# A change to a kernel

A Trainium2 kernel in Tile. Each change is traced through the code before it is run; then its result is given, and at the end why.

## The reference

~~~python
import numpy as np
import jax
import jax.numpy as jnp
def _softmax(x, axis=-1):
    return jax.nn.softmax(x, axis=axis)
def _gelu(x):
    return jax.nn.gelu(x, approximate=True)
def _silu(x):
    return jax.nn.silu(x)
def _sigmoid(x):
    return jax.nn.sigmoid(x)
def _layernorm(x, axis=-1, eps=1e-5):
    m = jnp.mean(x, axis=axis, keepdims=True)
    v = jnp.var(x, axis=axis, keepdims=True)
    return (x - m) / jnp.sqrt(v + eps)
def _scatter_add(tgt, idx, src, axis=0):
    return tgt.at[idx].add(src)
def _segment_sum(src, seg, n):
    return jax.ops.segment_sum(src, seg, n)
kernel_name = 'mk_conv_preact_d2_conv_nchw384_e232f1'
def setup_inputs(seed: int = 0):
    np.random.seed(seed)
    _w = jnp.asarray
    def _rec_inputs():
        import jax
        import jax.numpy as jnp
        _gk = jax.random.key(seed)
        x = -0.0001538 + 1 * jax.random.normal(jax.random.fold_in(_gk, 1), (16, 384, 32, 32), jnp.float32)
        return x
    x = _rec_inputs()
    def _L0_conv_setup():
        import jax, jax.numpy as jnp
        import numpy as np
        B, C, H, W = (16, 384, 32, 32)
        NUM_HEADS = 8
        HEAD_DIM = C // NUM_HEADS
        SCALE = HEAD_DIM ** (-0.5)
        key = jax.random.key(seed)
        k0, k1, k2, k3 = jax.random.split(key, 4)
        s = 0.02
        return {'x': jax.random.normal(k0, (B, C, H, W), dtype=jnp.float32), 'w_qkv': jax.random.normal(k1, (3 * C, C), dtype=jnp.float32) * s, 'w_proj': jax.random.normal(k2, (C, C), dtype=jnp.float32) * s, 'b_proj': jax.random.normal(k3, (C,), dtype=jnp.float32) * s}
    _L0_conv_all = _L0_conv_setup()
    _L0_conv_in = {k: v for k, v in _L0_conv_all.items() if k in ('w_qkv', 'w_proj', 'b_proj', )}
    del _L0_conv_all
    def _L1_conv_setup():
        import jax, jax.numpy as jnp
        import numpy as np
        STRIDE = 1
        PAD = 3
        def _dwconv(x, w, stride, pad):
            C = x.shape[1]
            return jax.lax.conv_general_dilated(x, w, window_strides=(stride, stride), padding=[(pad, pad), (pad, pad)], dimension_numbers=('NCHW', 'OIHW', 'NCHW'), feature_group_count=C)
        key = jax.random.key(seed)
        k1, k2 = jax.random.split(key)
        x = jax.random.normal(k1, (16, 384, 64, 64), dtype=jnp.float32)
        k_sz = 7
        fan_out = 1 * k_sz * k_sz
        std = np.sqrt(2.0 / fan_out).astype(np.float32)
        weight = jax.random.normal(k2, (384, 1, k_sz, k_sz), dtype=jnp.float32) * std
        return {'x': x, 'weight': weight}
    _L1_conv_all = _L1_conv_setup()
    _L1_conv_in = {k: v for k, v in _L1_conv_all.items() if k in ('weight', )}
    del _L1_conv_all
    return {
        "x": x,
        "L0_conv_w_qkv": _L0_conv_in["w_qkv"],
        "L0_conv_w_proj": _L0_conv_in["w_proj"],
        "L0_conv_b_proj": _L0_conv_in["b_proj"],
        "L1_conv_weight": _L1_conv_in["weight"],
    }
def reference(x, L0_conv_w_qkv, L0_conv_w_proj, L0_conv_b_proj, L1_conv_weight):
    import jax
    import jax.numpy as jnp
    def _L0_conv_ref(x, w_qkv, w_proj, b_proj):
        import jax, jax.numpy as jnp
        import numpy as np
        B, C, H, W = (16, 384, 32, 32)
        NUM_HEADS = 8
        HEAD_DIM = C // NUM_HEADS
        SCALE = HEAD_DIM ** (-0.5)
        b, c, h, w = x.shape
        n = h * w
        xt = x.reshape(b, c, n).transpose(0, 2, 1)
        qkv = jnp.einsum('bnc,oc->bno', xt, w_qkv)
        qkv = qkv.reshape(b, n, 3, NUM_HEADS, HEAD_DIM).transpose(2, 0, 3, 1, 4)
        q, k, v = (qkv[0], qkv[1], qkv[2])
        attn = jnp.einsum('bhnd,bhmd->bhnm', q, k) * SCALE
        attn = jax.nn.softmax(attn, axis=-1)
        out = jnp.einsum('bhnm,bhmd->bhnd', attn, v)
        out = out.transpose(0, 2, 1, 3).reshape(b, n, c)
        out = jnp.einsum('bnc,oc->bno', out, w_proj) + b_proj
        return out.transpose(0, 2, 1).reshape(b, c, h, w)
    def _L1_conv_ref(x, weight):
        import jax, jax.numpy as jnp
        import numpy as np
        STRIDE = 1
        PAD = 3
        def _dwconv(x, w, stride, pad):
            C = x.shape[1]
            return jax.lax.conv_general_dilated(x, w, window_strides=(stride, stride), padding=[(pad, pad), (pad, pad)], dimension_numbers=('NCHW', 'OIHW', 'NCHW'), feature_group_count=C)
        w_sym = (weight + jnp.rot90(weight, k=1, axes=(2, 3)) + jnp.rot90(weight, k=2, axes=(2, 3)) + jnp.rot90(weight, k=3, axes=(2, 3))) * 0.25
        return _dwconv(x, w_sym, STRIDE, PAD)
    def _gn(v, G=32, eps=1e-5):
        B_, C_, H_, W_ = v.shape
        g = v.reshape(B_, G, C_ // G, H_, W_)
        m = jnp.mean(g, axis=(2, 3, 4), keepdims=True)
        s = jnp.var(g, axis=(2, 3, 4), keepdims=True)
        return ((g - m) / jnp.sqrt(s + eps)).reshape(v.shape)
    def _ln_c(v, eps=1e-6):
        m = jnp.mean(v, axis=1, keepdims=True)
        s = jnp.var(v, axis=1, keepdims=True)
        return (v - m) / jnp.sqrt(s + eps)
    def _ln_t(v, eps=1e-5):
        m = jnp.mean(v, axis=-1, keepdims=True)
        s = jnp.var(v, axis=-1, keepdims=True)
        return (v - m) / jnp.sqrt(s + eps)
    def _to_tokens(v):
        B_, C_, H_, W_ = v.shape
        return v.reshape(B_, C_, H_ * W_).transpose(0, 2, 1)
    def _from_tokens(t, like):
        B_, C_, H_, W_ = like.shape
        return t.transpose(0, 2, 1).reshape(B_, C_, H_, W_)
    x = x + _L0_conv_ref(_gn(x), L0_conv_w_qkv, L0_conv_w_proj, L0_conv_b_proj)
    x = x + _L1_conv_ref(_gn(x), L1_conv_weight)
    return x
~~~

## The kernel

This version passes the check below.

~~~python
import heapq
from collections import deque
from contextlib import ExitStack
import concourse.bass as bass
import concourse.tile as tile
from concourse import mybir
from concourse.masks import make_identity
from concourse._compat import with_exitstack
F32 = mybir.dt.float32
I32 = mybir.dt.int32
AF = mybir.ActivationFunctionType
ALU = mybir.AluOpType
AX = mybir.AxisListType
P = 128
HEADS = 8
GROUPS = 32
EPS = 1e-5
SUM_LOW, SUM_HIGH = 1e-20, 1e20
def head_rows(C):
    D = C // HEADS
    rows = []
    for t in range(3):
        for j in range(2):
            rows += [(2 * t + j) * D + d for d in range(D)]
            rows += [(6 + j) * D + 16 * t + d for d in range(16)]
    return rows
@with_exitstack
def kernel_body(
    ctx: ExitStack,
    tc: tile.TileContext,
    x: bass.AP,
    w_qk_t: bass.AP,
    w_v_t: bass.AP,
    w_proj_t: bass.AP,
    b_proj: bass.AP,
    w_conv: bass.AP,
    out: bass.AP,
):
    nc = tc.nc
    B, C, H, W = x.shape
    N = H * W
    NK = C // P
    D = C // HEADS
    NP = HEADS // 2
    NT = N // P
    HALF = N // 2
    KS = w_conv.shape[2]
    PAD = KS // 2
    SCALE = D ** (-0.5)
    U = NP * B
    PER = C // GROUPS
    SC = 2 * N // P
    VW = HEADS * (D + 1) + 64 - (D + 1)
    TAPS = sorted(
        ((i - PAD, j - PAD) for i in range(KS) for j in range(KS)), key=lambda t: t != (0, 0)
    )
    consts = ctx.enter_context(tc.tile_pool(name="consts", bufs=1))
    again = consts.tile([1, 1], I32, name="again")
    wsym = consts.tile([P, NK, KS, KS], F32, name="wsym")
    with tc.tile_pool(name="wcpool", bufs=1) as wcpool:
        wc = wcpool.tile([P, NK, KS, KS], F32, name="wc")
        nc.gpsimd.dma_start(
            wc.rearrange("p k i j -> p k (i j)"),
            w_conv.rearrange("(k p) o i j -> p k (o i j)", p=P),
        )
        w90 = wcpool.tile([P, NK, KS, KS], F32, name="w90")
        nc.vector.tensor_tensor(
            w90, wc, wc[:, :, :, ::-1].rearrange("p k a b -> p k b a"), ALU.add
        )
        nc.vector.tensor_tensor(wc, w90, w90[:, :, ::-1, ::-1], ALU.add)
        nc.vector.tensor_scalar(wsym, wc, 0.25, None, ALU.mult)
    def run(general):
        tag = "g" if general else "f"
        with ExitStack() as stack:
            if not general:
                stack.enter_context(tc.manual_schedule())
            def pool(name, bufs, **kw):
                return stack.enter_context(tc.tile_pool(name=f"{name}_{tag}", bufs=bufs, **kw))
            wpool = pool("wpool", 1)
            xpool = pool("xpool", 1)
            rpool = pool("rpool", 6)
            npool = pool("npool", 6)
            qkpool = pool("qkpool", 5)
            epool = pool("epool", 6)
            opool = pool("opool", 6)
            tpool = pool("tpool", 2)
            small = pool("small", 2)
            ddram = pool("ddram", 3, space=bass.MemoryType.DRAM)
            ps_s = pool("ps_s", 3, space=bass.MemoryType.PSUM)
            ps_o = pool("ps_o", 2, space=bass.MemoryType.PSUM)
            def psum(name):
                return ps_s.tile([P, 2, HALF], F32, tag="s", name=name)
            xns, x1s, qks, os_, accs, es, xn1s = {}, {}, {}, {}, {}, {}, {}
            def flat(t):
                return t.rearrange("p h n -> p (h n)")
            def halves(t):
                return t.rearrange("p (h n) -> p h n", h=2)
            def load_x(b):
                xns[b] = xpool.tile([P, NK, N], F32, tag="x", name=f"x_{b}")
                for k in range(NK):
                    nc.sync.dma_start(
                        xns[b][:, k, :], x[b, k * P : (k + 1) * P].rearrange("p h w -> p (h w)")
                    )
            load_x(0)
            wqk = wpool.tile([P, NK, 2, NK, P], F32, name="wqk")
            nc.sync.dma_start(
                wqk.rearrange("p k s t c -> p k (s t c)"), w_qk_t.rearrange("(k p) c -> p k c", p=P)
            )
            wv = wpool.tile([P, NK, C], F32, name="wv")
            nc.sync.dma_start(wv, w_v_t.rearrange("(k p) c -> p k c", p=P))
            wp = wpool.tile([P, NK, C], F32, name="wp")
            nc.sync.dma_start(wp, w_proj_t.rearrange("(k p) c -> p k c", p=P))
            bp = wpool.tile([P, NK], F32, name="bp")
            with nc.allow_non_contiguous_dma(reason="one small vector"):
                nc.sync.dma_start(bp, b_proj.rearrange("(k p) -> p k", p=P))
            mhalf = wpool.tile([GROUPS, 1], F32, name="mhalf")
            nc.gpsimd.memset(mhalf, -0.5)
            sums = wpool.tile([P, U, SC], F32, name="sums")
            vs = []
            for i in range(2):
                t = wpool.tile([P, NT, VW], F32, name=f"v_{i}")
                nc.gpsimd.memset(t, 1.0)
                vs.append(t)
            ident = wpool.tile([P, P], F32, name="ident")
            make_identity(nc, ident)
            class Stats:
                def __init__(self, name):
                    self.name = name
                    self.bs = small.tile([P, NK, 12], F32, tag="bs", name=f"bs_{name}")
                def channels(self, src, k):
                    for h in range(2):
                        nc.vector.bn_stats(
                            self.bs[:, k, 6 * h : 6 * h + 6], src[:, h * HALF : (h + 1) * HALF]
                        )
                def gather(self):
                    ch_d = ddram.tile([C, 12], F32, tag="ch", name=f"ch_{self.name}")
                    nc.gpsimd.dma_start(ch_d.rearrange("(k p) s -> p k s", p=P), self.bs)
                    self.gs = small.tile([GROUPS, PER * 12], F32, tag="gs", name=f"gs_{self.name}")
                    nc.gpsimd.dma_start(self.gs, ch_d.rearrange("(g e) s -> g (e s)", e=PER))
                def groups(self):
                    mv = small.tile([GROUPS, 2], F32, tag="mv", name=f"mv_{self.name}")
                    nc.vector.bn_aggr(mv, self.gs)
                    ve = small.tile([GROUPS, 1], F32, tag="ve", name=f"ve_{self.name}")
                    nc.gpsimd.tensor_scalar(ve, mv[:, 1:2], EPS, None, ALU.add)
                    af = small.tile([GROUPS, 2], F32, tag="af", name=f"af_{self.name}")
                    nc.gpsimd.tensor_tensor(af[:, 0:1], ve, mhalf, ALU.pow)
                    nc.gpsimd.tensor_tensor(af[:, 1:2], mv[:, 0:1], af[:, 0:1], ALU.mult)
                    nc.gpsimd.tensor_scalar(af[:, 1:2], af[:, 1:2], -1.0, None, ALU.mult)
                    gr_d = ddram.tile([GROUPS, PER, 2], F32, tag="gr", name=f"gr_{self.name}")
                    nc.gpsimd.dma_start(
                        gr_d, af.unsqueeze(1).to_broadcast([GROUPS, PER, 2])
                    )
                    self.sc = small.tile([P, NK, 2], F32, tag="sc", name=f"sc_{self.name}")
                    nc.gpsimd.dma_start(
                        self.sc, gr_d.rearrange("g e s -> (g e) s").rearrange("(k p) s -> p k s", p=P)
                    )
                def apply(self, dst, src, k):
                    nc.scalar.activation(
                        dst,
                        src,
                        AF.Identity,
                        bias=self.sc[:, k, 1:2],
                        scale=self.sc[:, k, 0:1],
                    )
                def apply_aside(self, dst, src, k):
                    nc.gpsimd.tensor_scalar(
                        dst, src, self.sc[:, k, 0:1], self.sc[:, k, 1:2], ALU.mult, ALU.add
                    )
            def qk_step(b, t, s):
                u = NP * b + t
                if s == 0:
                    qks[u] = qkpool.tile([P, 2, N], F32, tag="qk", name=f"qk_{u}")
                ps = psum(f"ps_qk_{u}_{s}")
                for k in range(NK):
                    for h in range(2):
                        nc.tensor.matmul(
                            ps[:, h, :],
                            lhsT=wqk[:, k, s, t, :],
                            rhs=xns[b][:, k, h * HALF : (h + 1) * HALF],
                            start=(k == 0),
                            stop=(k == NK - 1),
                        )
                nc.scalar.copy(halves(qks[u][:, s, :]), ps)
            def qk_rest(b):
                u = NP * b + NK
                qks[u] = qkpool.tile([P, 2, N], F32, tag="qk", name=f"qk_{u}")
                for t in range(NK):
                    for j in range(2):
                        r = 64 * j
                        nc.sync.dma_start(
                            qks[u][r + 16 * t : r + 16 * t + 16],
                            qks[NP * b + t][r + D : r + 64],
                        )
            def v_step(b, t2):
                ps = psum(f"ps_v_{b}_{t2}")
                for j in range(2):
                    t = 2 * t2 + j
                    for k in range(NK):
                        nc.tensor.matmul(
                            ps[:, j, 0:C],
                            lhsT=xns[b][:, k, t * P : (t + 1) * P],
                            rhs=wv[:, k, :],
                            start=(k == 0),
                            stop=(k == NK - 1),
                        )
                for j in range(2):
                    dst = vs[b % 2][:, 2 * t2 + j, 0 : HEADS * (D + 1)]
                    nc.scalar.copy(
                        dst.rearrange("p (h d) -> p h d", d=D + 1)[:, :, 0:D],
                        ps[:, j, 0:C].rearrange("p (h d) -> p h d", d=D),
                    )
            def v_of(u, i, j):
                b, p = divmod(u, NP)
                c = (2 * p + j) * (D + 1)
                return vs[b % 2][:, i, c : c + 64]
            def s_step(n):
                u, h, i = n // (2 * NT), n // NT % 2, n % NT
                ps = psum(f"ps_s_{n}")
                for j in range(2):
                    r = slice(64 * j, 64 * j + D)
                    nc.tensor.matmul(
                        ps[:, j, :],
                        lhsT=qks[u][r, 1, i * P : (i + 1) * P],
                        rhs=qks[u][r, 0, h * HALF : (h + 1) * HALF],
                        start=True,
                        stop=True,
                    )
                es[n] = epool.tile([P, 2, HALF], F32, tag="e", name=f"e_{n}")
                nc.scalar.activation(es[n], ps, AF.Exp, scale=SCALE)
            def av_step(n):
                u, h, i = n // (2 * NT), n // NT % 2, n % NT
                if i == 0:
                    accs[u, h] = ps_o.tile([P, HALF], F32, tag="acc", name=f"acc_{u}_{h}")
                e = es.pop(n)
                for j in range(2):
                    nc.tensor.matmul(
                        accs[u, h][64 * j : 64 * j + 64, :],
                        lhsT=v_of(u, i, j),
                        rhs=e[:, j, :],
                        start=(i == 0),
                        stop=(i == NT - 1),
                    )
            def take(u, h):
                if h == 0:
                    os_[u] = opool.tile([P, N], F32, tag="o", name=f"o_{u}")
                nc.scalar.copy(os_[u][:, h * HALF : (h + 1) * HALF], accs.pop((u, h)))
            def sums_out(u):
                sum_d = ddram.tile([2, N], F32, tag="sum", name=f"sum_{u}")
                for j in range(2):
                    r = 64 * j + D
                    nc.sync.dma_start(sum_d[j : j + 1, :], os_[u][r : r + 1, :])
                nc.sync.dma_start(sums[:, u, :], sum_d.rearrange("j (p c) -> (j p) c", c=SC))
            invs = {}
            def invert(u):
                rec = small.tile([P, SC], F32, tag="rec", name=f"rec_{u}")
                nc.vector.reciprocal(rec, sums[:, u, :])
                inv_d = ddram.tile([2, N], F32, tag="inv", name=f"inv_{u}")
                nc.sync.dma_start(inv_d.rearrange("j (p c) -> (j p) c", c=SC), rec)
                invs[u] = tpool.tile([P, N], F32, tag="t", name=f"inv_{u}")
                for j in range(2):
                    nc.sync.dma_start(
                        invs[u][64 * j : 64 * j + 64, :], inv_d[j : j + 1, :].to_broadcast([64, N])
                    )
            def divide(u):
                b, p = divmod(u, NP)
                nc.vector.tensor_tensor(os_[u], os_[u], invs.pop(u), ALU.mult)
                if p == NP - 1:
                    for t in range(NK):
                        for j in range(2):
                            r = 64 * j
                            nc.sync.dma_start(
                                os_[NP * b + t][r + D : r + 64, :],
                                os_[u][r + 16 * t : r + 16 * t + 16, :],
                            )
            def proj_step(b, o):
                ps = psum(f"ps_proj_{b}_{o}")
                for t in range(NK):
                    for h in range(2):
                        nc.tensor.matmul(
                            ps[:, h, :],
                            lhsT=wp[:, t, o * P : (o + 1) * P],
                            rhs=os_[NP * b + t][:, h * HALF : (h + 1) * HALF],
                            start=(t == 0),
                            stop=(t == NK - 1),
                        )
                x1s[b, o] = rpool.tile([P, N], F32, tag="x1", name=f"x1_{b}_{o}")
                nc.scalar.activation(halves(x1s[b, o]), ps, AF.Identity, bias=bp[:, o : o + 1])
                nc.gpsimd.dma_start(
                    x1s[b, o],
                    x[b, o * P : (o + 1) * P].rearrange("p h w -> p (h w)"),
                    accum_op=ALU.add,
                )
            def region(d):
                return slice(max(0, -d), H - max(0, d)), slice(max(0, d), H - max(0, -d))
            def conv_begin(st, b, k):
                xn1s[b, k] = npool.tile([P, N], F32, tag="xn1", name=f"xn1_{b}_{k}")
                st.apply_aside(xn1s[b, k], x1s[b, k], k)
            def conv_tap(b, k, dy, dx):
                (oy, iy), (ox, ix) = region(dy), region(dx)
                acc = x1s[b, k].rearrange("p (h w) -> p h w", w=W)[:, oy, ox]
                nc.vector.scalar_tensor_tensor(
                    acc,
                    xn1s[b, k].rearrange("p (h w) -> p h w", w=W)[:, iy, ix],
                    wsym[:, k, dy + PAD, dx + PAD : dx + PAD + 1],
                    acc,
                    ALU.mult,
                    ALU.add,
                )
            def conv_end(b, k):
                nc.gpsimd.dma_start(
                    out[b, k * P : (k + 1) * P].rearrange("p h w -> p (h w)"), x1s.pop((b, k))
                )
            DM = 2 * N // P
            diags = []
            def diagonal(k, n):
                if n % DM == 0:
                    diags.append(flat(qkpool.tile([P, 2, N], F32, tag="qk", name=f"diag_{n}")))
                dy, dx = TAPS[n]
                nc.scalar.mul(
                    diags[-1][:, n % DM * P : (n % DM + 1) * P],
                    ident,
                    wsym[:, k, dy + PAD, dx + PAD : dx + PAD + 1],
                )
            def conv_on_pe(b, k):
                HH = H // 2
                ps = psum(f"ps_conv_{b}_{k}")
                img = xn1s[b, k].rearrange("p (h w) -> p h w", w=W)
                for h in range(2):
                    for n, (dy, dx) in enumerate(TAPS):
                        _, (ox, ix) = region(dy), region(dx)
                        lo = max(h * HH, -dy)
                        hi = min((h + 1) * HH, H - dy)
                        nc.tensor.matmul(
                            ps[:, h, :].rearrange("p (y x) -> p y x", x=W)[
                                :, lo - h * HH : hi - h * HH, ox
                            ],
                            lhsT=diags[n // DM][:, n % DM * P : (n % DM + 1) * P],
                            rhs=img[:, lo + dy : hi + dy, ix],
                            start=(n == 0),
                            stop=(n == len(TAPS) - 1),
                        )
                nc.vector.tensor_tensor(halves(x1s[b, k]), ps, halves(x1s[b, k]), ALU.add)
                conv_end(b, k)
            def exact_step(u, i):
                if i == 0:
                    os_[u] = opool.tile([P, N], F32, tag="o", name=f"o_{u}")
                for j in range(2):
                    r = slice(64 * j, 64 * j + D)
                    ps = psum(f"ps_s_{u}_{i}_{j}")
                    for k in range(2):
                        nc.tensor.matmul(
                            ps[:, k, :],
                            lhsT=qks[u][r, 0, i * P : (i + 1) * P],
                            rhs=qks[u][r, 1, k * HALF : (k + 1) * HALF],
                            start=True,
                            stop=True,
                        )
                    mx = small.tile([P, 1], F32, tag="mx", name=f"mx_{u}_{i}_{j}")
                    nc.vector.tensor_reduce(mx, ps, AX.XY, ALU.max)
                    nc.vector.tensor_scalar(mx, mx, -SCALE, None, ALU.mult)
                    e = epool.tile([P, 2, HALF], F32, tag="e", name=f"e_{u}_{i}_{j}")
                    nc.scalar.activation(e, ps, AF.Exp, bias=mx, scale=SCALE)
                    pt = psum(f"ps_t_{u}_{i}_{j}")
                    for k in range(NT):
                        c = slice(k * P, (k + 1) * P)
                        nc.tensor.transpose(flat(pt)[:, c], flat(e)[:, c], ident)
                    et = epool.tile([P, 2, HALF], F32, tag="e", name=f"et_{u}_{i}_{j}")
                    nc.vector.tensor_copy(et, pt)
                    pa = psum(f"ps_a_{u}_{i}_{j}")
                    rows = slice(64 * j, 64 * j + 64)
                    for k in range(NT):
                        nc.tensor.matmul(
                            pa[rows, 0, 0:P],
                            lhsT=v_of(u, k, j),
                            rhs=flat(et)[:, k * P : (k + 1) * P],
                            start=(k == 0),
                            stop=(k == NT - 1),
                        )
                    nc.scalar.copy(os_[u][rows, i * P : (i + 1) * P], pa[rows, 0, 0:P])
            if general:
                for b in range(B):
                    if b:
                        load_x(b)
                    st = Stats(f"x_{b}")
                    for k in range(NK):
                        st.channels(xns[b][:, k, :], k)
                    st.gather()
                    st.groups()
                    for k in range(NK):
                        st.apply(xns[b][:, k, :], xns[b][:, k, :], k)
                    for t in range(NK):
                        for s in range(2):
                            qk_step(b, t, s)
                    qk_rest(b)
                    for t2 in range(NT // 2):
                        v_step(b, t2)
                    for u in range(NP * b, NP * b + NP):
                        for i in range(NT):
                            exact_step(u, i)
                        sums_out(u)
                        invert(u)
                        divide(u)
                    st = Stats(f"x1_{b}")
                    for o in range(NK):
                        proj_step(b, o)
                        st.channels(x1s[b, o], o)
                    st.gather()
                    st.groups()
                    for k in range(NK):
                        conv_begin(st, b, k)
                        for dy, dx in TAPS:
                            conv_tap(b, k, dy, dx)
                        conv_end(b, k)
                return
            US_STEP, US_TURN, US_QK, US_V, US_PROJ = 1.716, 0.353, 5.3, 4.0, 5.3
            clock, vclock = 0.0, 0.0
            later, count = [], 0
            chains, active = deque(), []
            NS = U * 2 * NT
            GS = 4
            PER_B = 2 * NT * NP
            def now():
                return max(clock, vclock)
            def after(wait, cost, f):
                nonlocal count
                count += 1
                heapq.heappush(later, (now() + wait, count, cost, f))
            def us_tap(dy, dx):
                return ((H - abs(dy)) * (W - abs(dx)) + (130 if len(active) > 1 else 270)) / 940
            def tap():
                while len(active) < NK and chains:
                    active.append([*chains.popleft(), 0])
                if not active:
                    return 0.0
                c = active.pop(0)
                b, k, n = c
                conv_tap(b, k, *TAPS[n])
                c[2] += 1
                took = us_tap(*TAPS[n])
                if c[2] < len(TAPS):
                    active.append(c)
                else:
                    conv_end(b, k)
                return took
            def catch_up(to):
                nonlocal vclock
                while vclock < to:
                    if later and later[0][0] <= vclock:
                        _, _, cost, f = heapq.heappop(later)
                        vclock += cost
                        f()
                        continue
                    took = tap()
                    if took:
                        vclock += took
                    else:
                        vclock = min([to] + [t[0] for t in later[:1]])
            chunks, proj = deque(), deque()
            ready = {}
            x1_stats = {}
            last = (B - 1, NK - 1)
            def issue(c):
                nonlocal clock
                kind, b, i = c
                if kind == "qk":
                    qk_step(b, *divmod(i, 2))
                    clock += US_QK
                elif kind == "rest":
                    qk_rest(b)
                else:
                    v_step(b, i)
                    clock += US_V
                    if i == NT // 2 - 1 and b + 1 < B:
                        begin_x(b + 1)
            def project(b):
                nonlocal clock
                for o in range(NK):
                    proj_step(b, o)
                    clock += US_PROJ
                    after(8.0, 1.3, lambda o=o: x1_part(b, o))
            def x1_part(b, k):
                if k == 0:
                    x1_stats[b] = Stats(f"x1_{b}")
                st = x1_stats[b]
                st.channels(x1s[b, k], k)
                if k == NK - 1:
                    st.gather()
                    after(7.0, 0.8, lambda: x1_groups(b, st))
            def x1_groups(b, st):
                st.groups()
                after(9.0, 0.0, lambda: x1_chains(b, st))
            def x1_chains(b, st):
                order = range(NK) if b != last[0] else range(NK - 1, -1, -1)
                for k in order:
                    conv_begin(st, b, k)
                if b == last[0]:
                    conv_on_pe(*last)
                after(
                    6.0, 0.0, lambda: chains.extend((b, k) for k in range(NK) if (b, k) != last)
                )
            def begin_x(b):
                load_x(b)
                after(10.0, 3.8, lambda: x_channels(b))
            def x_channels(b):
                st = Stats(f"x_{b}")
                for k in range(NK):
                    st.channels(xns[b][:, k, :], k)
                st.gather()
                after(12.0, 0.8, lambda: x_groups(b, st))
            def x_groups(b, st):
                st.groups()
                after(35.0, 0.0, lambda: x_apply(b, st))
            def x_apply(b, st):
                for k in range(NK):
                    st.apply(xns[b][:, k, :], xns[b][:, k, :], k)
                ready[b] = now() + 6.0
            def finish(u):
                sums_out(u)
                after(7.0, 0.3, lambda: finish2(u))
            def finish2(u):
                invert(u)
                after(9.5, 1.3, lambda: finish3(u))
            def finish3(u):
                b, p = divmod(u, NP)
                divide(u)
                if p == NP - 1:
                    proj.append((now() + 4.0, b))
            def queue(b):
                chunks.extend(("qk", b, i) for i in range(4))
                chunks.extend(("v", b, i) for i in range(2))
                chunks.extend(("qk", b, i) for i in range(4, 6))
                chunks.extend(("v", b, i) for i in range(2, 4))
                chunks.append(("rest", b, 0))
            st = Stats("x_0")
            for k in range(NK):
                st.channels(xns[0][:, k, :], k)
            st.gather()
            st.groups()
            for k in range(NK):
                st.apply(xns[0][:, k, :], xns[0][:, k, :], k)
            ready[0] = 0.0
            queue(0)
            while chunks:
                issue(chunks.popleft())
            vclock = clock
            credit = 0.0
            for n0 in range(0, NS, GS):
                b, r = divmod(n0, PER_B)
                if r == 0:
                    while chunks:
                        issue(chunks.popleft())
                    if b + 1 < B:
                        queue(b + 1)
                for n in range(n0, n0 + GS):
                    s_step(n)
                for n in range(n0, n0 + GS):
                    av_step(n)
                    u, h, i = n // (2 * NT), n // NT % 2, n % NT
                    if i == NT - 1:
                        take(u, h)
                        if h == 1:
                            finish(u)
                clock += GS * US_STEP + US_TURN
                credit = min(credit + 12.0 * GS / PER_B, 2.0)
                if proj and proj[0][0] <= clock:
                    project(proj.popleft()[1])
                elif credit >= 2:
                    while chunks and credit >= 1:
                        kind, cb, i = chunks[0]
                        first = {"qk": 2 * NT * (i // 2), "v": 0, "rest": 2 * NT * 3}[kind]
                        if ready.get(cb, 1e9) > clock or r + GS < first:
                            break
                        issue(chunks.popleft())
                        credit -= 1
                catch_up(clock)
                if b == last[0] and r >= PER_B // 4:
                    for n in range(len(TAPS)):
                        if n // 5 == (r - PER_B // 4) // GS:
                            diagonal(last[1], n)
            while later or proj or chains or active:
                if proj:
                    clock = max(clock, proj[0][0])
                    project(proj.popleft()[1])
                else:
                    clock = now() + 1.0
                catch_up(clock)
            lim = small.tile([P, 2], F32, tag="lim", name="lim")
            every = sums.rearrange("p u c -> p (u c)")
            nc.vector.tensor_reduce(lim[:, 0:1], every, AX.X, ALU.max)
            nc.vector.tensor_reduce(lim[:, 1:2], every, AX.X, ALU.min)
            nc.vector.tensor_scalar(lim[:, 0:1], lim[:, 0:1], SUM_HIGH, None, ALU.is_le)
            nc.vector.tensor_scalar(lim[:, 1:2], lim[:, 1:2], SUM_LOW, None, ALU.is_ge)
            ones = small.tile([P, 1], F32, tag="ones", name="ones")
            nc.vector.memset(ones, 1.0)
            ps = psum("ps_again")
            nc.tensor.matmul(ps[0:1, 0, 0:2], lhsT=ones, rhs=lim, start=True, stop=True)
            good = small.tile([1, 1], F32, tag="good", name="good")
            nc.vector.tensor_reduce(good, ps[0:1, 0, 0:2], AX.X, ALU.add)
            nc.vector.tensor_scalar(again, good, -1.0, 2.0 * P, ALU.mult, ALU.add)
    run(False)
    redo = nc.values_load(again[0:1, 0:1], min_val=0, max_val=2 * P)
    with tc.If(redo > 0):
        run(True)
def kernel(x, L0_conv_w_qkv, L0_conv_w_proj, L0_conv_b_proj, L1_conv_weight):
    import numpy as np
    import concourse.bacc as bacc
    from concourse.bass_utils import run_bass_kernel_spmd
    C = x.shape[1]
    rows = np.array(head_rows(C))
    w_qkv = np.asarray(L0_conv_w_qkv)
    arrays = {
        "x": np.ascontiguousarray(x),
        "w_qk_t": np.ascontiguousarray(w_qkv[np.concatenate([rows, C + rows])].T),
        "w_v_t": np.ascontiguousarray(w_qkv[2 * C :].T),
        "w_proj_t": np.ascontiguousarray(np.asarray(L0_conv_w_proj).T[rows]),
        "b_proj": np.ascontiguousarray(L0_conv_b_proj),
        "w_conv": np.ascontiguousarray(L1_conv_weight),
    }
    nc = bacc.Bacc("TRN2", target_bir_lowering=False, num_devices=1)
    args = [
        nc.dram_tensor(f"in_{name}", a.shape, mybir.dt.from_np(a.dtype), kind="ExternalInput").ap()
        for name, a in arrays.items()
    ]
    out = nc.dram_tensor("out", tuple(x.shape), F32, kind="ExternalOutput").ap()
    with tile.TileContext(nc) as tc:
        kernel_body(tc, *args, out)
    r = run_bass_kernel_spmd(nc, [{f"in_{name}": a for name, a in arrays.items()}], core_ids=[0])
    return r.results[0]["out"]
~~~

## The check

Each version is built for the chip and then run in the instruction-level simulator with its race detector on. The run must end, and the outputs must be finite and agree with the reference within bounds. A version can fail by a data race, a semaphore race, a deadlock, NaN or inf, wrong values, a read of memory that it has not written, or a refusal by the build. The simulator fills memory that was never written with NaN and refuses most reads of bytes that still belong to an earlier tile. Tile gives a tile its slot at its first write; tiles of one tag take their slots in the order in which the code first writes them, while other ready work may be reordered; a deadlock over slots is found when the kernel is built.

## Change 1, to the kernel above

~~~diff
--- before.py
+++ after.py
@@ -86,11 +86,15 @@
             tpool = pool("tpool", 2)
             small = pool("small", 2)
             ddram = pool("ddram", 3, space=bass.MemoryType.DRAM)
+            dconv = pool("dconv", 1, space=bass.MemoryType.DRAM)
             ps_s = pool("ps_s", 3, space=bass.MemoryType.PSUM)
             ps_o = pool("ps_o", 2, space=bass.MemoryType.PSUM)
             def psum(name):
                 return ps_s.tile([P, 2, HALF], F32, tag="s", name=name)
             xns, x1s, qks, os_, accs, es, xn1s = {}, {}, {}, {}, {}, {}, {}
+            xds, shs, pss, mats = {}, {}, {}, {}
+            PE_K = [NK - 1, NK - 2]
+            PE_TILES = [(b, k) for b in (B - 2, B - 1) for k in PE_K]
             def flat(t):
                 return t.rearrange("p h n -> p (h n)")
             def halves(t):
@@ -123,6 +127,8 @@
                 vs.append(t)
             ident = wpool.tile([P, P], F32, name="ident")
             make_identity(nc, ident)
+            eye = wpool.tile([P, P // 4], F32, name="eye")
+            wsh = wpool.tile([P, 2, 4, 2, KS], F32, name="wsh")
             class Stats:
                 def __init__(self, name):
                     self.name = name
@@ -154,17 +160,18 @@
                     nc.gpsimd.dma_start(
                         self.sc, gr_d.rearrange("g e s -> (g e) s").rearrange("(k p) s -> p k s", p=P)
                     )
-                def apply(self, dst, src, k):
+                def apply(self, dst, src, k, engine=None):
+                    if engine is not None:
+                        engine.tensor_scalar(
+                            dst, src, self.sc[:, k, 0:1], self.sc[:, k, 1:2], ALU.mult, ALU.add
+                        )
+                        return
                     nc.scalar.activation(
                         dst,
                         src,
                         AF.Identity,
                         bias=self.sc[:, k, 1:2],
                         scale=self.sc[:, k, 0:1],
-                    )
-                def apply_aside(self, dst, src, k):
-                    nc.gpsimd.tensor_scalar(
-                        dst, src, self.sc[:, k, 0:1], self.sc[:, k, 1:2], ALU.mult, ALU.add
                     )
             def qk_step(b, t, s):
                 u = NP * b + t
@@ -290,13 +297,13 @@
                     x[b, o * P : (o + 1) * P].rearrange("p h w -> p (h w)"),
                     accum_op=ALU.add,
                 )
-            def region(d):
-                return slice(max(0, -d), H - max(0, d)), slice(max(0, d), H - max(0, -d))
-            def conv_begin(st, b, k):
+            def region(*ds):
+                return [(slice(max(0, -d), H - max(0, d)), slice(max(0, d), H - max(0, -d))) for d in ds]
+            def conv_begin(st, b, k, engine):
                 xn1s[b, k] = npool.tile([P, N], F32, tag="xn1", name=f"xn1_{b}_{k}")
-                st.apply_aside(xn1s[b, k], x1s[b, k], k)
+                st.apply(xn1s[b, k], x1s[b, k], k, engine)
             def conv_tap(b, k, dy, dx):
-                (oy, iy), (ox, ix) = region(dy), region(dx)
+                (oy, iy), (ox, ix) = region(dy, dx)
                 acc = x1s[b, k].rearrange("p (h w) -> p h w", w=W)[:, oy, ox]
                 nc.vector.scalar_tensor_tensor(
                     acc,
@@ -310,36 +317,96 @@
                 nc.gpsimd.dma_start(
                     out[b, k * P : (k + 1) * P].rearrange("p h w -> p (h w)"), x1s.pop((b, k))
                 )
-            DM = 2 * N // P
-            diags = []
-            def diagonal(k, n):
-                if n % DM == 0:
-                    diags.append(flat(qkpool.tile([P, 2, N], F32, tag="qk", name=f"diag_{n}")))
-                dy, dx = TAPS[n]
-                nc.scalar.mul(
-                    diags[-1][:, n % DM * P : (n % DM + 1) * P],
-                    ident,
-                    wsym[:, k, dy + PAD, dx + PAD : dx + PAD + 1],
+            SH, CH = 4, P // 4
+            ROWS = H // 2 + 4
+            XROWS = H + 2 * PAD + 1
+            XW = XROWS * W
+            def conv_prepare():
+                w_d = dconv.tile([C, 2 * SH * KS], F32, tag="w", name="w_d")
+                zero = tpool.tile([P, N], F32, tag="t", name="zero")[:, 0 : SH * W]
+                nc.gpsimd.memset(zero, 0.0)
+                w_rows = w_d.rearrange("(k p) t -> p k t", p=P)
+                with nc.allow_non_contiguous_dma(reason="small, once"):
+                    nc.gpsimd.dma_start(
+                        w_rows[:, :, 0 : KS * KS], wsym.rearrange("p k i j -> p k (i j)")
+                    )
+                    nc.gpsimd.dma_start(
+                        w_rows[:, :, KS * KS :],
+                        zero[:, 0 : NK * KS].rearrange("p (k t) -> p k t", k=NK),
+                    )
+                    for n, k in enumerate(PE_K):
+                        for q in range(2 * SH):
+                            nc.gpsimd.dma_start(
+                                wsh[CH * (q % SH) : CH * (q % SH + 1), n, :, q // SH, :],
+                                bass.AP(
+                                    w_d.tensor,
+                                    w_d.offset + (k * P * 2 * SH + q) * KS,
+                                    [[2 * SH * KS, CH], [CH * 2 * SH * KS, SH], [1, KS]],
+                                ),
+                            )
+                for bk in PE_TILES:
+                    xds[bk] = dconv.tile([P, XW], F32, tag=f"x_{len(xds)}", name=f"xd_{len(xds)}")
+                    nc.gpsimd.dma_start(xds[bk][:, 0 : PAD * W], zero[:, 0 : PAD * W])
+                    nc.gpsimd.dma_start(xds[bk][:, (PAD + H) * W :], zero)
+                for q in range(SH):
+                    src = ident[:, CH * q : CH * (q + 1)]
+                    if q == 0:
+                        nc.gpsimd.tensor_copy(eye, src)
+                    else:
+                        nc.gpsimd.tensor_tensor(eye, eye, src, ALU.add)
+            def conv_matrices(n, dst):
+                dst = dst[:, 0 : SH * 2 * KS * CH].rearrange("p (i t c) -> p i t c", i=SH, c=CH)
+                for i in range(SH):
+                    nc.vector.tensor_tensor(
+                        dst[:, i],
+                        eye.unsqueeze(1).to_broadcast([P, 2 * KS, CH]),
+                        wsh[:, n, i].rearrange("p b d -> p (b d)").unsqueeze(2).to_broadcast(
+                            [P, 2 * KS, CH]
+                        ),
+                        ALU.mult,
+                    )
+                mats[PE_K[n]] = dst
+            def conv_store(b, k):
+                nc.sync.dma_start(xds[b, k][:, PAD * W : (PAD + H) * W], xn1s[b, k])
+            def conv_load(b, k, h, a):
+                t = qkpool.tile([P, 2, N], F32, tag="qk", name=f"sh_{b}_{k}_{h}_{a}")
+                xd = xds[b, k]
+                for q in range(SH):
+                    nc.sync.dma_start(
+                        t[CH * q : CH * (q + 1), :, 0 : ROWS * W],
+                        bass.AP(
+                            xd.tensor,
+                            xd.offset + 2 * a * CH * XW + (h * H // 2 + q) * W,
+                            [[XW, CH], [CH * XW, 2], [1, ROWS * W]],
+                        ),
+                    )
+                shs[b, k, h, a] = t
+            def conv_on_pe(b, k, h):
+                if h == 0:
+                    pss[b, k] = psum(f"ps_conv_{b}_{k}")
+                order = sorted(
+                    ((d0, dx) for d0 in range(2) for dx in range(-PAD, PAD + 1)),
+                    key=lambda t: t[1] != 0,
                 )
-            def conv_on_pe(b, k):
-                HH = H // 2
-                ps = psum(f"ps_conv_{b}_{k}")
-                img = xn1s[b, k].rearrange("p (h w) -> p h w", w=W)
-                for h in range(2):
-                    for n, (dy, dx) in enumerate(TAPS):
-                        _, (ox, ix) = region(dy), region(dx)
-                        lo = max(h * HH, -dy)
-                        hi = min((h + 1) * HH, H - dy)
+                for n, (d0, dx) in enumerate(order):
+                    _, (ox, ix) = region(0, dx)
+                    for i in range(SH):
+                        src = shs[b, k, h, i // 2][:, i % 2, 0 : ROWS * W]
                         nc.tensor.matmul(
-                            ps[:, h, :].rearrange("p (y x) -> p y x", x=W)[
-                                :, lo - h * HH : hi - h * HH, ox
+                            pss[b, k][CH * i : CH * (i + 1), h, :].rearrange(
+                                "p (y x) -> p y x", x=W
+                            )[:, :, ox],
+                            lhsT=mats[k][:, i, d0 * KS + dx + PAD, :],
+                            rhs=src.rearrange("p (y x) -> p y x", x=W)[
+                                :, SH * d0 : SH * d0 + H // 2, ix
                             ],
-                            lhsT=diags[n // DM][:, n % DM * P : (n % DM + 1) * P],
-                            rhs=img[:, lo + dy : hi + dy, ix],
                             start=(n == 0),
-                            stop=(n == len(TAPS) - 1),
-                        )
-                nc.vector.tensor_tensor(halves(x1s[b, k]), ps, halves(x1s[b, k]), ALU.add)
+                            stop=(n == len(order) - 1),
+                        )
+            def conv_on_pe_end(b, k):
+                nc.vector.tensor_tensor(
+                    halves(x1s[b, k]), pss.pop((b, k)), halves(x1s[b, k]), ALU.add
+                )
                 conv_end(b, k)
             def exact_step(u, i):
                 if i == 0:
@@ -407,7 +474,7 @@
                     st.gather()
                     st.groups()
                     for k in range(NK):
-                        conv_begin(st, b, k)
+                        conv_begin(st, b, k, nc.gpsimd)
                         for dy, dx in TAPS:
                             conv_tap(b, k, dy, dx)
                         conv_end(b, k)
@@ -458,7 +525,7 @@
             chunks, proj = deque(), deque()
             ready = {}
             x1_stats = {}
-            last = (B - 1, NK - 1)
+            pe_conv, pe_loads = deque(), deque((bk, h, a) for bk in PE_TILES for h in range(2) for a in range(2))
             def issue(c):
                 nonlocal clock
                 kind, b, i = c
@@ -490,13 +557,17 @@
                 st.groups()
                 after(9.0, 0.0, lambda: x1_chains(b, st))
             def x1_chains(b, st):
-                order = range(NK) if b != last[0] else range(NK - 1, -1, -1)
-                for k in order:
-                    conv_begin(st, b, k)
-                if b == last[0]:
-                    conv_on_pe(*last)
+                on_pe = [t for t in PE_TILES if t[0] == b]
+                for k in range(NK - 1, -1, -1):
+                    tail = b == B - 1
+                    conv_begin(st, b, k, (nc.vector, nc.gpsimd, None)[k] if tail else nc.gpsimd)
+                    if (b, k) in on_pe:
+                        conv_store(b, k)
+                        pe_conv.append((b, k))
                 after(
-                    6.0, 0.0, lambda: chains.extend((b, k) for k in range(NK) if (b, k) != last)
+                    1.0 if b == B - 1 else 6.0,
+                    0.0,
+                    lambda: chains.extend((b, k) for k in range(NK) if (b, k) not in on_pe),
                 )
             def begin_x(b):
                 load_x(b)
@@ -543,6 +614,38 @@
             while chunks:
                 issue(chunks.popleft())
             vclock = clock
+            def check_sums():
+                lim = small.tile([P, 2], F32, tag="lim", name="lim")
+                every = sums.rearrange("p u c -> p (u c)")
+                nc.vector.tensor_reduce(lim[:, 0:1], every, AX.X, ALU.max)
+                nc.vector.tensor_reduce(lim[:, 1:2], every, AX.X, ALU.min)
+                nc.vector.tensor_scalar(lim[:, 0:1], lim[:, 0:1], SUM_HIGH, None, ALU.is_le)
+                nc.vector.tensor_scalar(lim[:, 1:2], lim[:, 1:2], SUM_LOW, None, ALU.is_ge)
+                ones = small.tile([P, 1], F32, tag="ones", name="ones")
+                nc.vector.memset(ones, 1.0)
+                ps = psum("ps_again")
+                nc.tensor.matmul(ps[0:1, 0, 0:2], lhsT=ones, rhs=lim, start=True, stop=True)
+                good = small.tile([1, 1], F32, tag="good", name="good")
+                nc.vector.tensor_reduce(good, ps[0:1, 0, 0:2], AX.X, ALU.add)
+                nc.vector.tensor_scalar(again, good, -1.0, 2.0 * P, ALU.mult, ALU.add)
+            def flat2(t):
+                return t.rearrange("p a n -> p (a n)")
+            def loads(n):
+                for _ in range(min(n, len(pe_loads))):
+                    (b, k), h, a = pe_loads.popleft()
+                    conv_load(b, k, h, a)
+            def tile_on_pe():
+                nonlocal clock
+                b, k = pe_conv.popleft()
+                for h in range(2):
+                    while (b, k, h, 1) not in shs:
+                        loads(1)
+                    conv_on_pe(b, k, h)
+                    clock += 12.5
+                    if pe_loads and pe_loads[0][0] in xn1s:
+                        loads(2)
+                    catch_up(clock)
+                after(1.0, 1.2, lambda: conv_on_pe_end(b, k))
             credit = 0.0
             for n0 in range(0, NS, GS):
                 b, r = divmod(n0, PER_B)
@@ -573,30 +676,29 @@
                         issue(chunks.popleft())
                         credit -= 1
                 catch_up(clock)
-                if b == last[0] and r >= PER_B // 4:
-                    for n in range(len(TAPS)):
-                        if n // 5 == (r - PER_B // 4) // GS:
-                            diagonal(last[1], n)
-            while later or proj or chains or active:
+                if b == 1 and r == 0:
+                    conv_prepare()
+                if b == B - 1:
+                    if r == 4 * GS:
+                        conv_matrices(0, flat2(xpool.tile([P, NK, N], F32, tag="x", name="mat_0")))
+                    if r == 6 * GS:
+                        conv_matrices(1, flat2(qkpool.tile([P, 2, N], F32, tag="qk", name="mat_1")))
+                    if r in (10 * GS, 12 * GS, 14 * GS):
+                        loads(1)
+            clock += 20.0
+            catch_up(clock)
+            check_sums()
+            tile_on_pe()
+            while later or proj or chains or active or pe_conv:
                 if proj:
-                    clock = max(clock, proj[0][0])
                     project(proj.popleft()[1])
+                    clock += 2.0
+                elif pe_conv:
+                    tile_on_pe()
+                    continue
                 else:
                     clock = now() + 1.0
                 catch_up(clock)
-            lim = small.tile([P, 2], F32, tag="lim", name="lim")
-            every = sums.rearrange("p u c -> p (u c)")
-            nc.vector.tensor_reduce(lim[:, 0:1], every, AX.X, ALU.max)
-            nc.vector.tensor_reduce(lim[:, 1:2], every, AX.X, ALU.min)
-            nc.vector.tensor_scalar(lim[:, 0:1], lim[:, 0:1], SUM_HIGH, None, ALU.is_le)
-            nc.vector.tensor_scalar(lim[:, 1:2], lim[:, 1:2], SUM_LOW, None, ALU.is_ge)
-            ones = small.tile([P, 1], F32, tag="ones", name="ones")
-            nc.vector.memset(ones, 1.0)
-            ps = psum("ps_again")
-            nc.tensor.matmul(ps[0:1, 0, 0:2], lhsT=ones, rhs=lim, start=True, stop=True)
-            good = small.tile([1, 1], F32, tag="good", name="good")
-            nc.vector.tensor_reduce(good, ps[0:1, 0, 0:2], AX.X, ALU.add)
-            nc.vector.tensor_scalar(again, good, -1.0, 2.0 * P, ALU.mult, ALU.add)
     run(False)
     redo = nc.values_load(again[0:1, 0:1], min_val=0, max_val=2 * P)
     with tc.If(redo > 0):
~~~

### Trace

1. The hunks in order.
 - Pools: a DRAM pool `dconv` is added, with the dicts `xds, shs, pss, mats`. `PE_K`=[2,1]. `PE_TILES`=(14,2),(14,1),(15,2),(15,1).
 - `wpool`: gains `eye` [128,32] and `wsh` [128,2,4,2,7].
 - `Stats.apply` takes an engine, `apply_aside` goes, and `region` returns a list.
 - The diagonal convolution is replaced by `conv_prepare`, `conv_matrices`, `conv_store`, `conv_load`, `conv_on_pe(b,k,h)` and `conv_on_pe_end`. These use tags `t`, `x`, `qk` and psum `s`.
 - `x1_chains` stores the PE tiles and queues them.
 - The sum check moves into `check_sums`; `loads` and `tile_on_pe` are new.
 - The main loop and tail call these.

2. SBUF space, since `wpool` grows.
 - Constants are about 640 bytes a partition. The old `wpool` is 9216+4608+4608+64+4096+26048+512=49152, and the new tiles add 128+448.
 - The rest: x 12288, x1 24576, xn1 24576, qk 40960, e 24576, o 24576, t 8192, small about 2048.
 - The sum is about 212160. The Trainium skill's SBUF page gives about 208 KiB usable, which is 212992. It fits by roughly 800 bytes.

3. Do the weights land under the right tap? `w_d` rows hold 49 weights and 7 zeros, 56 in all. The zeros come from `zero[:, 0 : NK * KS]`, 21 columns of a memset 128. For q, the source starts at (k·128·8+q)·7 with steps 56, 32·56, 1. So `wsh[32(q%4)+c, n, i, q//4, dx]` is channel 32i+c, tap row q. For q=7 it is the zero row. The write of `w_d` precedes the reads on the page. This closes.

4. Does the shifted image match? `XROWS`=39, so XW=1248. The pads are columns 0:96 and 1120:1248, widths 96 and 128, and both are written in `conv_prepare`. `conv_load` reads padded rows 16h+q to 16h+q+19, at most 16+3+19=38. The matmul uses rows 4·d0 to 4·d0+15, and output y meets padded row 16h+y+q+4·d0, which is tap row q+4·d0. The indices agree.

5. PSUM groups: for each i the output is partitions 32i:32i+32 of bank h. `order` puts dx=0 first, so the `start` matmul covers all 512 columns. The Trainium skill's PSUM page says a first matmul clears one bank over the quadrants it writes. The four groups i are in different quadrants, so none clears another's bits. The lhsT is [128,32] at a start partition of 0, and the column positions 0/32/64/96 are legal. No fault here.

6. Slots for the matrices: `mat_0` takes tag `x` at b=15, r=16. The last readers of `xns[15]` were issued when r was 0, and no later `load_x` follows. `conv_matrices` writes 1792 columns of 3072, and later reads only those. `mat_1` at r=24 takes the fifth `qk` slot, free since u=59 ended; the other four hold u=60..63. The loads at r=40, 48 and 56 take the slots of u=60, 61 and 62, whose score steps end at r=15, 31 and 47.

7. Are the image rows of `xds[14,2]` stored before the load at r=40? With T the start of batch 15, `finish(59)` leads to `divide` and then to a projection in one of the first groups of batch 15, by r=12. The three `x1_part` calls fall by T+52, `x1_groups` near T+59, and `x1_chains(14)` near T+69, in group r=28. Its lines `conv_store(b, k)` and `pe_conv.append((b, k))` come before r=40. That is in order, and `pe_conv` holds (14,2),(14,1).

8. Number the entries of `pe_loads` 0 to 15, four per tile: h0a0, h0a1, h1a0, h1a1. Entries 0, 1 and 2 are taken in the main loop. The tail calls `tile_on_pe()` for (14,2).
 - h=0: key (14,2,0,1) is present. After the matmuls, `pe_loads[0][0]` is (14,2), in `xn1s`, so `loads(2)` takes 3 and 4.
 - h=1: entry 3 is present. The head is (14,1), so entries 5 and 6 are taken.
 Each reuses a `qk` slot whose reads were already issued, so there is no slot cycle.

9. The `while` loop comes next. `finish3(63)` ran in the catch-up after `clock += 20.0`, so `proj` holds batch 15 and `project(15)` is issued. Let C be the clock then. The x1 parts are due at C+13.3, C+18.6 and C+23.9. The clock becomes 15.9+2 later, C+17.9, and only part 0 is run.

10. The next pass finds `proj` empty and `pe_conv` holding (14,1). For h=0, key (14,1,0,1) is entry 5, present. Then `clock += 12.5`, and before `catch_up(clock)` stands `if pe_loads and pe_loads[0][0] in xn1s: loads(2)`. The head is entry 7, (14,1) h1a1, which passes. Does the test also cover the second entry? It looks only at the head. `loads(2)` pops entry 8 as well: (15,2), h=0, a=0, with no check.

11. Who has written `xds[15,2]` by then? `conv_prepare` wrote only columns 0:96 and 1120:1248. Columns 96:1120 are written by `conv_store(15,2)` in `x1_chains(15)`. That comes after `x1_part` 2, the gather (+7) and the groups (+9), and part 2 has not been run. Entry 8 therefore reads padded rows 0 to 22, of which rows 3 to 22 have never been written. Tile can order only accesses that the code has already made, so the later store becomes a write after this read.

12. Could another line reload it? `shs[b, k, h, a] = t` records the stale tile, and the `while (b, k, h, 1) not in shs` loop asks only about a=1. Entry 8 is not fetched again. Different timing of `finish3` could only make `project(15)` later, and it is never before the tail. So this holds on every schedule.

13. Remaining places: three psum slots suffice, as each `conv_on_pe_end` is due 1 µs after its tile and runs in one of the next two catch-ups. `check_sums` follows `sums_out(63)`. In the general run `eye` and `wsh` are never accessed. None of these precedes the finding.

14. Weighing: one certain fault is found, the load of (15,2) h0a0 ahead of its store. It reads DRAM bytes never written, which the simulator fills with NaN, and those would reach channels 256..319 of the last image. The first event is the read itself, so the forecast is an unwritten read, with NaN as its consequence.

Verdict before the run: it reads memory that it has not written, or goes out of bounds (chance of passing: 4 in 100).

### Result

The version produced NaN or inf.

~~~text
NonfiniteError: xd_2_961 has 34816 nan elements, 85%
~~~

## Trying a fix

Steps 10 and 11 found it: `xd_2_961` is likely `xds[15,2]`, the third of `PE_TILES`. The piece q=0 of h=0 reads 32·2·640 = 40960 elements, rows 0 to 19 of each channel. Only rows 0 to 2 are written, leaving 32·2·17·32 = 34816, or 85%.

~~~diff
--- before.py
+++ after.py
@@ -633,4 +633,6 @@
             def loads(n):
                 for _ in range(min(n, len(pe_loads))):
+                    if pe_loads[0][0] not in xn1s:
+                        break
                     (b, k), h, a = pe_loads.popleft()
                     conv_load(b, k, h, a)
~~~

Each entry is now tested, for every caller, and `xn1s` gains a key only just before `conv_store`. Entry 8 waits until `tile_on_pe` takes (15,2) from `pe_conv`, so the `while` loop cannot spin: that tile is stored. The order of `qk` tiles and the clock arithmetic stay, and at most four loads are needed beside `mat_1`. What remains is a fault in the last two tiles that the NaN hid; their indices match those of batch 14. Chance of passing: 88 in 100.

The patched version passed the check.

The patched version passed; it was not run on a chip. It cures the fault: `loads` now stops at the first entry with no key in `xn1s`. "`xn1s` gains a key only just before `conv_store`" holds for the tiles of `PE_TILES` only; the others get a key in `conv_begin` and no store, but `pe_loads` never holds them. Given up is the early load of (15,2) h0a0, which had no stored image to read.

## Why change 1 failed

A load may be issued only after the store that fills its source, since Tile orders only the accesses that the code has already made; step 11 gives this rule. Before the change the convolution on the tensor engine had no such pair: `conv_on_pe` read `xn1s[b, k]` in SBUF, and `x1_chains` called it after `conv_begin` had written that tile.

On a chip (not run) the load would also precede its store. `shs` keeps the stale tile, so the h=0 half of channels 256 to 319 of the last image would be convolved from whatever DRAM held.

The trace in hindsight. The forecast was right: the event is the unwritten read of `xds[15,2]`, which the run reports as NaN. Step 10 decided it by asking whether the head test covers the second entry popped. Step 9's times recount: parts at C+13.3, C+18.6 and C+23.9 against C+17.9, so only part 0 runs. Step 9 is likely false in one point that does no harm: it has `finish3(63)` run in the catch-up after `clock += 20.0`. With chain (14,0) still active, the taps likely step over the 0.2 µs in which the last group's catch-up could run `finish2(63)`. Then `finish2(63)` runs only after the 20 µs are added, and `now()` makes `finish3(63)` due 9.5 µs past that clock. It runs in the catch-up inside `tile_on_pe()` for (14,2), and `project(15)` still comes next. The result names no other place. The patched version shows that the new indexing, matrices, space and PSUM use of steps 2 to 6 pass the check.

To carry over. When a prefetch pops several queue entries under one readiness test, check that the test is applied to each entry, and run the queue by hand across the boundary between a stored tile and one whose store is not yet issued.
